# A change to a kernel

A Trainium2 kernel in Tile. Each change is traced through the code before it is run; then its result is given, and at the end why.

## The inputs

From the reference program:

~~~python
kernel_name = 'mk_pixart_resid_d2_seqx_r8_7837e1'
~~~

The reference program's inputs, by name, type and shape:

~~~text
x: float32 [16, 128, 128]
cond_1024: float32 [16, 128]
ctx_1024: float32 [16, 77, 128]
L0_xcond_attn1_wq: float32 [128, 1024]
L0_xcond_attn1_wk: float32 [128, 1024]
L0_xcond_attn1_wv: float32 [128, 1024]
L0_xcond_attn1_wo: float32 [1024, 128]
L0_xcond_attn1_bo: float32 [128]
L0_xcond_attn2_wq: float32 [128, 1024]
L0_xcond_attn2_wk: float32 [128, 1024]
L0_xcond_attn2_wv: float32 [128, 1024]
L0_xcond_attn2_wo: float32 [1024, 128]
L0_xcond_attn2_bo: float32 [128]
L0_xcond_ff_w1: float32 [128, 1024]
L0_xcond_ff_b1: float32 [1024]
L0_xcond_ff_w2: float32 [512, 128]
L0_xcond_ff_b2: float32 [128]
L0_xcond_norm1_w: float32 [128, 256]
L0_xcond_norm1_b: float32 [256]
L0_xcond_norm2_w: float32 [128, 256]
L0_xcond_norm2_b: float32 [256]
L0_xcond_norm3_w: float32 [128, 256]
L0_xcond_norm3_b: float32 [256]
L0_ffn_sg: float32 [352, 128]
L0_ffn_su: float32 [352, 128]
L0_ffn_sd: float32 [128, 352]
L0_ffn_rg: float32 [7, 352, 128]
L0_ffn_ru: float32 [7, 352, 128]
L0_ffn_rd: float32 [7, 128, 352]
L0_ffn_wr: float32 [7, 128]
L0_ffn_rb: float32 [7]
L1_xcond_q_mu: float32 [1, 1, 128]
L1_xcond_q_logsig: float32 [1, 1, 128]
L1_xcond_lnkv_g: float32 [128]
L1_xcond_lnkv_b: float32 [128]
L1_xcond_lnq_g: float32 [128]
L1_xcond_lnq_b: float32 [128]
L1_xcond_lnm_g: float32 [128]
L1_xcond_lnm_b: float32 [128]
L1_xcond_lnp_g: float32 [128]
L1_xcond_lnp_b: float32 [128]
L1_xcond_wk: float32 [128, 128]
L1_xcond_bk: float32 [128]
L1_xcond_wv: float32 [128, 128]
L1_xcond_bv: float32 [128]
L1_xcond_wq: float32 [128, 128]
L1_xcond_bq: float32 [128]
L1_xcond_wu: float32 [128, 128]
L1_xcond_bu: float32 [128]
L1_xcond_w1: float32 [128, 128]
L1_xcond_b1: float32 [128]
L1_xcond_w2: float32 [128, 128]
L1_xcond_b2: float32 [128]
L1_ffn_w_gate: float32 [128, 8]
L1_ffn_b_gate: float32 [8]
L1_ffn_W1: float32 [8, 128, 512]
L1_ffn_b1: float32 [8, 512]
L1_ffn_W2: float32 [8, 512, 128]
L1_ffn_b2: float32 [8, 128]
~~~

## The kernel

This version passes the check below. Parts that the changes do not touch are left out, as marked.

~~~python
import math
from contextlib import ExitStack
import concourse.bass as bass
import concourse.tile as tile
from concourse import mybir
from concourse._compat import with_exitstack
from concourse.ap import dram_disjoint_views
from concourse.masks import make_identity
F32 = mybir.dt.float32
I32 = mybir.dt.int32
AF = mybir.ActivationFunctionType
ALU = mybir.AluOpType
AX = mybir.AxisListType
PSUM = bass.MemoryType.PSUM
P = 128
B = 16
D = 128
NC = 77
H = 16
DH = 64
EX0 = 8
I0 = 352
EX1 = 8
M1 = 512
T_SLOTS = 3
LN_EPS = 1e-5
PARTS = ((0, 12), (12, 4))
WBUFS = 6
WT = 1156
IP = 384
def n_tiles(pairs, ne):
    return (pairs + ne * (P - 1)) // P
C_NORM = 0
C_FFB1 = 6
C_LNKV, C_LNQ, C_LNM = 14, 16, 18
C_BK, C_BV, C_BQ, C_B1S = 20, 21, 22, 23
N_COLS = 24
(R_BO1, R_BO2, R_FFB2, R_QMU, R_QLS, R_LNPG, R_LNPB, R_BU, R_B2S) = range(9)
R_COND = 9
R_SMALL = 25
N_ROWS = 25 * 128 + 23
@with_exitstack
def pixart_kernel(
    ctx: ExitStack,
    tc: tile.TileContext,
    x: bass.AP,
    ctx_tok: bass.AP,
    ctx_feat: bass.AP,
    cond_t: bass.AP,
    cols: bass.AP,
    rows: bass.AP,
    norm_w: bass.AP,
    attn_w: bass.AP,
    glu_w: bass.AP,
    moe0_w: bass.AP,
    slot_w: bass.AP,
    moe1_w: bass.AP,
    gate_w: bass.AP,
    out: bass.AP,
):
    nc = tc.nc
    V, S, G, PE = nc.vector, nc.scalar, nc.gpsimd, nc.tensor
    const = ctx.enter_context(tc.tile_pool(name="const", bufs=1))
    sm = ctx.enter_context(tc.tile_pool(name="sm", bufs=6))
    zp = ctx.enter_context(tc.tile_pool(name="zp", bufs=2))
    att_ctx = ExitStack()
    psS = att_ctx.enter_context(tc.tile_pool(name="psS", bufs=2, space=PSUM))
    psT = att_ctx.enter_context(tc.tile_pool(name="psT", bufs=2, space=PSUM))
    psM = att_ctx.enter_context(tc.tile_pool(name="psM", bufs=2, space=PSUM))
    x0 = const.tile([P, B, D], F32, name="x0")
    r = const.tile([P, B, D], F32, name="r")
    cols_sb = const.tile([P, N_COLS], F32, name="cols_sb")
    condT = const.tile([P, B], F32, name="condT")
    attc = att_ctx.enter_context(tc.tile_pool(name="attc", bufs=1))
    normw = attc.tile([P, 6, D], F32, name="normw")
    ctxT = attc.tile([P, B * NC], F32, name="ctxT")
    brow = const.tile([P, 9, D], F32, name="brow")
    srow = const.tile([P, 23], F32, name="srow")
    gluw = const.tile([P, 12, D], F32, name="gluw")
    slotw = const.tile([P, 6, D], F32, name="slotw")
    gatew = const.tile([P, 15], F32, name="gatew")
    wsh = const.tile([P, 3 * IP], F32, name="wsh")
    xr = x.rearrange("b s d -> s b d")
    dma = nc.sync.dma_start
    wpool = att_ctx.enter_context(tc.tile_pool(name="w", bufs=4))
    def load_w(src, n, name):
        t = wpool.tile([P, n], F32, name=name, tag="w")
        dma(out=t, in_=src)
        return t
    dma(out=x0[:, 0:2, :], in_=xr[:, 0:2, :])
    dma(out=cols_sb, in_=cols)
    dma(out=condT, in_=cond_t)
    dma(out=normw, in_=norm_w.rearrange("p (k d) -> p k d", d=D))
    w_att = [load_w(attn_w[0], 2048, "wa0"), load_w(attn_w[1], 2048, "wa1")]
    dma(out=brow, in_=rows[0, 0 : 9 * D].partition_broadcast(P).rearrange("p (k d) -> p k d", d=D))
    dma(out=srow, in_=rows[0, R_SMALL * D : N_ROWS].partition_broadcast(P))
    for b in range(2, B, 2):
        dma(out=x0[:, b : b + 2, :], in_=xr[:, b : b + 2, :])
    dma(out=ctxT, in_=ctx_feat)
    w_att += [load_w(attn_w[2], 2048, "wa2"), load_w(attn_w[3], 2048, "wa3")]
    dma(out=gluw, in_=glu_w.rearrange("p (k d) -> p k d", d=D))
    dma(out=gatew, in_=gate_w)
    dma(out=wsh, in_=moe0_w[0:P, :])
    dma(out=slotw, in_=slot_w.rearrange("p (k d) -> p k d", d=D))
    dram = ctx.enter_context(tc.tile_pool(name="dram", bufs=1, space=bass.MemoryType.DRAM))
    zero_sb = zp.tile([P, 4, D], F32, name="zero_sb", tag="z")
    G.memset(zero_sb, 0.0)
    def scratch(nm, nt):
        z = dram.tile([nt * P, D], F32, name=f"sorted_z{nm}")
        y = dram.tile([nt * P, D], F32, name=f"sorted_y{nm}")
        for j in range(0, nt, 4):
            n = min(4, nt - j)
            dma(out=z[j * P : (j + n) * P, :].rearrange("(k p) d -> p k d", p=P), in_=zero_sb[:, :n, :])
        return z, y
    ident = const.tile([P, P], F32, name="ident")
    make_identity(nc, ident)
    def col(i, p=P):
        return cols_sb[:p, i : i + 1]
    ada_sc = const.tile([P, 3, B], F32, name="ada_sc")
    ada_sh = const.tile([P, 3, B], F32, name="ada_sh")
    for k in range(3):
        pe = psM.tile([P, 2, B], F32, name=f"ada{k}", tag="mm")
        for j in range(2):
            PE.matmul(pe[:, j, :], lhsT=normw[:, 2 * k + j, :], rhs=condT, start=True, stop=True)
        V.tensor_scalar(ada_sc[:, k, :], pe[:, 0, :], col(C_NORM + 2 * k), 1.0, ALU.add, ALU.add)
        V.tensor_scalar(ada_sh[:, k, :], pe[:, 1, :], col(C_NORM + 2 * k + 1), None, ALU.add)
    mhalf = const.tile([P, 4], F32, name="mhalf")
    G.memset(mhalf, -0.5)
    def small(nm, tag, p, n, lane):
        return sm.tile([P, 4], F32, name=f"{tag}{nm}", tag=f"{tag}{lane}", bufs=6 if lane == "" else 2)[:p, :n]
    def rsqrt(v, p, n, nm, lane):
        y = small(nm, "y", p, n, lane)
        G.tensor_tensor(y, v, mhalf[:p, :n], ALU.pow)
        return y
    def ln_stats(src, p, n, nm, lane="", mean_of="scaled"):
        st = sm.tile([P, 4, 6], F32, name=f"st{nm}", tag=f"st{lane}", bufs=6 if lane == "" else 2)[:p, :n, :]
        for i in range(n):
            V.bn_stats(st[:, i, :], src[:, i, :])
        me, qe, mo, qo = (st[:, :, k] for k in (1, 2, 4, 5))
        dm, mean, q = (small(nm, k, p, n, lane) for k in ("dm", "mv", "qq"))
        if lane != "" and mean_of:
            G.tensor_tensor(mean, me, mo, ALU.add)
            G.tensor_scalar(mean, mean, -0.5 if mean_of == "scaled" else 0.5, None, ALU.mult)
        V.tensor_tensor(dm, me, mo, ALU.subtract)
        V.scalar_tensor_tensor(q, qe, D * LN_EPS, qo, ALU.add, ALU.add)
        V.scalar_tensor_tensor(dm, dm, 0.25, dm, ALU.mult, ALU.mult)
        V.scalar_tensor_tensor(q, q, 1.0 / D, dm, ALU.mult, ALU.add)
        rs = rsqrt(q, p, n, nm, lane)
        if lane != "":
            if mean_of == "scaled":
                G.tensor_tensor(mean, mean, rs, ALU.mult)
            return rs, mean
        V.tensor_tensor(mean, me, mo, ALU.add)
        V.tensor_scalar(mean, mean, 0.5, None, ALU.mult)
        return rs, mean
    def normalize(dst, src, rs, mean, n):
        for i in range(n):
            V.tensor_scalar(
                dst[:, i, :], src[:, i, :], mean[:, i : i + 1], rs[:, i : i + 1], ALU.subtract, ALU.mult
            )
    def scale_shift(dst, src, rs, nmr, n):
        for i in range(n):
            V.tensor_scalar(dst[:, i, :], src[:, i, :], rs[:, i : i + 1], nmr[:, i : i + 1], ALU.mult, ALU.add)
    def t_tag(g):
        return "t"
    def scale_on(dst, src, rs, n, k):
        for i in range(k):
            V.tensor_scalar(dst[:, i, :], src[:, i, :], rs[:, i : i + 1], None, ALU.mult)
        for i in range(k, n):
            S.activation(dst[:, i, :], src[:, i, :], AF.Copy, scale=rs[:, i : i + 1])
    def transpose_n(z, p, n, nm, g=0):
        t = psT.tile([P, 4, P], F32, name=f"t{nm}", tag=t_tag(g))
        for i in range(n):
            PE.transpose(t[:, i, :p], z[:, i, :], ident[:p, :p])
        return t
    def row_add(ap, k, n):
        G.tensor_tensor(ap, ap, brow[:, k, :].unsqueeze(1).to_broadcast([P, n, D]), ALU.add)
    GB = 2
    GT = GB * P
    def attn_prologue(g, ap_):
        ph, gi = divmod(g, B // GB)
        b0 = gi * GB
        rg = r[:, b0 : b0 + GB, :]
        z = zp.tile([P, 4, D], F32, name=f"za{g}", tag="z")
# ... lines 185 to 192 left out
        hT = zp.tile([P, 512], F32, name=f"ha{g}", tag="h")
# ... lines 194 to 200 left out
        nk = P if ph == 0 else NC
        kvT = hT if ph == 0 else ctxT[:, b0 * NC : (b0 + GB) * NC]
        wqk, wvo = w_att[2 * ph], w_att[2 * ph + 1]
        qT = ap_.tile([P, 8, GT], F32, name=f"q{g}", tag="q")
        kT = ap_.tile([P, 8, GT], F32, name=f"k{g}", tag="k")
        v = ap_.tile([P, GB, H, DH], F32, name=f"v{g}", tag="v")
        for dst, src, w0, n in ((qT, hT, 0, GT), (kT, kvT, 1024, GB * nk)):
            for c in range(0, 8, 2):
                pq = psM.tile([P, 2, 256], F32, name=f"pq{g}_{w0}_{c}", tag="mm")
# ... lines 210 to 213 left out
        for i in range(GB):
            for hh in range(2):
                pv = psM.tile([P, 8, DH], F32, name=f"pv{g}_{i}_{hh}", tag="mm")
# ... lines 217 to 221 left out
        return dict(ph=ph, b0=b0, nk=nk, qT=qT, kT=kT, v=v, wo=wvo, g=g)
    def scores(st, i, hg, ap_):
        nk, nm = st["nk"], f"{st['g']}_{i}_{hg}"
        ps = psS.tile([P, 2, 512], F32, name=f"s{nm}", tag="s")
# ... lines 226 to 235 left out
        mx = sm.tile([P, 2, 4], F32, name=f"mx{nm}", tag="mx")
        V.tensor_reduce(mx, pv, AX.X, ALU.max)
        e = ap_.tile([P, 2, 4, P], F32, name=f"e{nm}", tag="e", bufs=4)[:, :, :, :nk]
        V.tensor_tensor(e, pv, mx.unsqueeze(3).to_broadcast([P, 2, 4, nk]), ALU.subtract)
        S.activation(e, e, AF.Exp, scale=1.0 / math.sqrt(DH))
        ri = sm.tile([P, 2, 4], F32, name=f"ri{nm}", tag="ri")
# ... lines 242 to 245 left out
    def attend_t(st, i, hg, e, ap_):
        nk, nm = st["nk"], f"{st['g']}_{i}_{hg}"
        eT = ap_.tile([P, 2, 4, P], F32, name=f"eT{nm}", tag="eT", bufs=3)
        for par in range(2):
            t = psT.tile([P, 4, P], F32, name=f"te{nm}_{par}", tag="t")
            for j in range(4):
                PE.transpose(t[:nk, j, :], e[:, par, j, :], ident)
            (S.copy if par == 0 else V.tensor_copy)(eT[:nk, par], t[:nk])
        return eT
    def attend_v(st, i, hg, eT, oT):
        nk, nm = st["nk"], f"{st['g']}_{i}_{hg}"
        po = psM.tile([P, 4, P], F32, name=f"po{nm}", tag="mm")
        for j in range(4):
            for par in range(2):
                PE.matmul(
                    po[par * DH : (par + 1) * DH, j, :], lhsT=st["v"][:nk, i, 8 * hg + 2 * j + par, :],
                    rhs=eT[:nk, par, j, :], start=True, stop=True,
                )
        (S.copy if hg == 0 else V.tensor_copy)(oT[:, 4 * hg : 4 * hg + 4, :], po)
    def attn_project(st, i, oT):
        b = st["b0"] + i
        y = psM.tile([P, D], F32, name=f"ya{st['g']}_{i}", tag="mm")
        for c in range(8):
            PE.matmul(
                y, lhsT=oT[:, c, :], rhs=st["wo"][:, 1024 + c * D : 1024 + (c + 1) * D],
                start=(c == 0), stop=(c == 7),
            )
        V.tensor_tensor(r[:, b, :], y, r[:, b, :], ALU.add)
    def norm_t(g, nm):
        rg = r[:, 4 * g : 4 * g + 4, :]
        rs, mean = ln_stats(rg, P, 4, nm)
        z = zp.tile([P, 4, D], F32, name=f"z{nm}", tag="z")
        normalize(z, rg, rs, mean, 4)
        return transpose_n(z, P, 4, nm, g)
    def glu_prologue(g):
        t = norm_t(g, f"gl{g}")
        hT = zp.tile([P, 512], F32, name=f"hg{g}", tag="h")
# ... lines 283 to 288 left out
        rg = r[:, 4 * g : 4 * g + 4, :]
# ... lines 290 to 292 left out
    def token_major(y, lhs, rhs, n):
        for t in range(4):
            for c in range(n):
                PE.matmul(
                    y[:, t, :], lhsT=lhs(c)[:, t * P : (t + 1) * P], rhs=rhs(c),
                    start=(c == 0), stop=(c == n - 1),
                )
    NG = 2 * B // GB
    ap_ = att_ctx.enter_context(tc.tile_pool(name="att", bufs=2))
    if True:
# ... lines 303 to 307 left out
        for n, (g, i) in enumerate(units):
# ... lines 309 to 317 left out
            oT = ap_.tile([P, 8, P], F32, name=f"oT{g}_{i}", tag="oT")
# ... lines 319 to 326 left out
    psS = ctx.enter_context(tc.tile_pool(name="psS2", bufs=3, space=PSUM))
    psX = ctx.enter_context(tc.tile_pool(name="psX", bufs=1, space=PSUM))
    psT = psM = ctx.enter_context(tc.tile_pool(name="psL", bufs=1, space=PSUM))
    def t_tag(g):
        return f"mm{g}"
    def wide(nm):
        return psS.tile([P, 512], F32, name=nm, tag="s")
    ph = ctx.enter_context(tc.tile_pool(name="ph", bufs=2))
    wt = ctx.enter_context(tc.tile_pool(name="wt", bufs=WBUFS))
    rt = ctx.enter_context(tc.tile_pool(name="rt", bufs=1))
    slp = ctx.enter_context(tc.tile_pool(name="slp", bufs=1))
    ctxn = slp.tile([NC, B, D], F32, name="ctxn")
    dma(out=ctxn, in_=ctx_tok.rearrange("b n d -> n b d"))
    cb = slp.tile([P, B, D], F32, name="cb")
# ... lines 341 to 344 left out
    def glu_body(g, hT):
        u = ph.tile([P, 4, 512], F32, name=f"u{g}", tag="act")
        for c in range(4):
            ps = {}
            for j in (1, 0):
                ps[j] = wide(f"glu{g}_{c}_{j}")
                PE.matmul(ps[j], lhsT=gluw[:, 4 * j + c, :], rhs=hT, start=True, stop=True)
            ge = ph.tile([P, 512], F32, name=f"ge{g}_{c}", tag="gate")
            S.activation(ge, ps[1], AF.Gelu, bias=col(C_FFB1 + 4 + c))
            V.scalar_tensor_tensor(u[:, c, :], ps[0], col(C_FFB1 + c), ge, ALU.add, ALU.mult)
        y = psX.tile([P, 4, D], F32, name=f"yg{g}", tag="x")
        token_major(y, lambda c: u[:, c, :], lambda c: gluw[:, 8 + c, :], 4)
        rg = r[:, 4 * g : 4 * g + 4, :]
        V.tensor_tensor(rg, y, rg, ALU.add)
    def one_hot_max(lg, ne, nm, oh, lane):
        m = small(nm, "m", P, 4, lane)
        V.tensor_reduce(m, lg, AX.X, ALU.max)
        V.tensor_tensor(oh, lg, m.unsqueeze(2).to_broadcast([P, 4, ne]), ALU.is_equal)
        desc = srow[:, 23 - ne : 23].unsqueeze(1).to_broadcast([P, 4, ne])
        V.tensor_tensor(oh, oh, desc, ALU.mult)
        f = small(nm, "f", P, 4, lane)
        V.tensor_reduce(f, oh, AX.X, ALU.max)
        V.tensor_tensor(oh, oh, f.unsqueeze(2).to_broadcast([P, 4, ne]), ALU.is_equal)
        return m
    def router(i, zT, w0, ne, bias0, nm):
        pl = psM.tile([P, 4, 8], F32, name=f"pl{nm}", tag=t_tag(i))
        for t in range(4):
            PE.matmul(pl[:, t, :ne], lhsT=zT[:, t * P : (t + 1) * P], rhs=gatew[:, w0 : w0 + ne], start=True, stop=True)
        lg = sm.tile([P, 4, 8], F32, name=f"lg{nm}", tag=f"lg{i}", bufs=1)[:, :, :ne]
        V.tensor_tensor(lg, pl[:, :, :ne], srow[:, bias0 : bias0 + ne].unsqueeze(1).to_broadcast([P, 4, ne]), ALU.add)
        return lg
    before = rt.tile([P, P], F32, name="before")
    G.memset(before, 1.0)
    G.affine_select(
        out=before, in_=before, compare_op=ALU.is_gt, fill=0.0, base=0, pattern=[[1, P]], channel_multiplier=-1
    )
    ones = rt.tile([P, P], F32, name="ones")
    G.memset(ones, 1.0)
    NTM = n_tiles(2 * PARTS[0][1] * P, EX0 - 1)
    tile0 = rt.tile([P, NTM], F32, name="tile0")
    G.iota(tile0, pattern=[[P, NTM]], base=0, channel_multiplier=0, allow_small_or_imprecise_dtypes=True)
    w_issue = []
    class Routed:
        def __init__(self, kind, part, ne, nk, w, w0):
            self.nm = nm = f"{kind}{part}_"
            self.part, self.ne, self.nk, self.w, self.w0 = part, ne, nk, w, w0
            self.chained = False
            self.then = None
            self.ws = []
            self.b0, self.nb = PARTS[part]
            nb = self.nb
            self.nt = n_tiles(nk * nb * P, ne)
            self.sz, self.sy = scratch(nm, self.nt)
            self.z = self.tile([P, nb, D], "z")
            self.oh = self.tile([P, nk, nb, ne], "oh")
            self.any = self.tile([P, nb + 1, ne], "any")
            self.cum = self.tile([P, nb + 1, ne], "cum")
            self.wk = self.tile([P, nk, nb], "wk")
            V.memset(self.any[:, nb, :], 0.0)
            V.memset(self.cum[:, 0, :], 0.0)
        def tile(self, shape, tag, dt=F32):
            return rt.tile(shape, dt, name=f"{tag}{self.nm}", tag=f"{tag}{self.part}")
        def group(self, i):
            return slice(4 * i, 4 * i + 4)
        def normed(self, i, nm):
            g = self.b0 // 4 + i
            rg = r[:, 4 * g : 4 * g + 4, :]
            rs, mean = ln_stats(rg, P, 4, nm, g)
            z = self.z[:, self.group(i), :]
            scale_shift(z, rg, rs, mean, 4)
            t = transpose_n(z, P, 4, nm, g)
            zT = rt.tile([P, 512], F32, name=f"zT{nm}", tag="zT", bufs=3)
            S.copy(zT, t.rearrange("p a b -> p (a b)"))
            return zT
        def count(self, i):
            for b in range(4 * i, 4 * i + 4):
                V.tensor_tensor(self.cum[:, b + 1, :], self.cum[:, b, :], self.any[:, b, :], ALU.add)
        def sort(self):
            nm, ne, nk, nt, nb = self.nm, self.ne, self.nk, self.nt, self.nb
            pr = psM.tile([P, nb + 1, ne], F32, name=f"rank{nm}", tag=t_tag(self.b0 // 4))
            PE.matmul(pr, lhsT=before, rhs=self.any, start=True, stop=False)
            PE.matmul(pr, lhsT=ones, rhs=self.cum, start=False, stop=True)
            ci = rt.tile([P, ne], I32, name=f"ci{nm}", tag="ci")
            V.tensor_scalar(ci, pr[:, nb, :], float(P - 1), None, ALU.add)
            V.tensor_scalar(ci, ci, 7, 7, ALU.logical_shift_right, ALU.logical_shift_left)
            sc = [rt.tile([P, 16], F32, name=f"sc{nm}{k}", tag=f"sc{k}") for k in range(4)]
            for t in sc:
                V.memset(t[:, :8], 0.0)
            V.tensor_copy(sc[0][:, 8 : 8 + ne], ci)
            for k in range(3):
                V.tensor_tensor(
                    sc[k + 1][:, 8 : 8 + ne], sc[k][:, 8 : 8 + ne], sc[k][:, 8 - (1 << k) : 8 + ne - (1 << k)], ALU.add
                )
            ends, starts = sc[3][:, 8 : 8 + ne], sc[3][:, 7 : 7 + ne]
            past = rt.tile([P, NTM, 8], F32, name=f"past{nm}", tag="past")[:1, :nt, :ne]
            V.tensor_tensor(
                past, tile0[:1, :nt].unsqueeze(2).to_broadcast([1, nt, ne]),
                ends[:1].unsqueeze(1).to_broadcast([1, nt, ne]), ALU.is_ge,
            )
            te = rt.tile([1, NTM], F32, name=f"te{nm}", tag="te")[:, :nt]
            V.tensor_reduce(te, past, AX.X, ALU.add)
            self.row = self.tile([1, nt], "row", I32)
            V.tensor_scalar(te, te, float(ne - 1), float(P), ALU.min, ALU.mult)
            V.tensor_scalar(self.row, te, float(self.w0), None, ALU.add)
            at = rt.tile([P, nb, ne], F32, name=f"at{nm}", tag="at")
            V.tensor_tensor(at, pr[:, :nb, :], starts.unsqueeze(1).to_broadcast([P, nb, ne]), ALU.add)
            V.tensor_tensor(self.oh, self.oh, at.unsqueeze(1).to_broadcast([P, nk, nb, ne]), ALU.mult)
            sl = rt.tile([P, nk, nb], F32, name=f"sl{nm}", tag="sl")
            V.tensor_reduce(sl, self.oh, AX.X, ALU.add)
            self.slot = self.tile([P, nk * nb], "slot", I32)
            V.tensor_copy(self.slot, sl.rearrange("p k b -> p (k b)"))
        def weights(self):
            j = len(self.ws)
            if j == self.nt:
                if self.then:
                    self.then.weights()
                return
            w = wt.tile([P, WT], F32, name=f"w{self.nm}{j}", tag="w")
            with tc.issue_after(w_issue[-1]) if w_issue else ExitStack():
                row = nc.sync.value_load(
                    self.row[0:1, j : j + 1], min_val=self.w0, max_val=self.w0 + (self.ne - 1) * P
                )
                w_issue.append(dma(out=w[:, : self.w.shape[1]], in_=self.w[bass.ds(row, P), :]).ins)
            self.ws.append(w)
        def scatter(self):
            if not self.chained:
                for _ in range(WBUFS - 1):
                    self.weights()
            nb = self.nb
            views = dram_disjoint_views(self.sz, self.nk * nb)
            for n in range(self.nk * nb):
                G.indirect_dma_start(
                    out=views[n], out_offset=bass.IndirectOffsetOnAxis(ap=self.slot[:, n : n + 1], axis=0),
                    in_=self.z[:, n % nb, :], in_offset=None,
                )
        def tiles(self, up, down):
            nt, zs, zT, acts = self.nt, {}, {}, {}
            def turn(j, t):
                if j % 4 == 0:
                    n = min(4, nt - j)
                    zs[0] = rt.tile([P, 4, D], F32, name=f"zs{self.nm}{j}", tag="zs", bufs=3)
                    dma(
                        out=zs[0][:, :n, :],
                        in_=self.sz[j * P : (j + n) * P, :].rearrange("(k p) d -> p k d", p=P),
                    )
                PE.transpose(t, zs[0][:, j % 4, :], ident)
                zT[j] = ph.tile([P, P], F32, name=f"zTn{self.nm}{j}", tag="zTn", bufs=3)
                S.copy(zT[j], t)
            def finish(j):
                y = psX.tile([P, D], F32, name=f"yn{self.nm}{j}", tag="x")
                ys = ph.tile([P, D], F32, name=f"ys{self.nm}{j}", tag="ysn", bufs=4)
                down(self.ws[j], acts[j], y, ys)
                self.weights()
                nc.scalar.dma_start(out=self.sy[j * P : (j + 1) * P, :], in_=ys)
            turn(0, psX.tile([P, P], F32, name=f"tn{self.nm}", tag="x"))
            for j in range(nt + 1):
                steps = up(self.ws[j], zT[j], f"{self.nm}{j}") if j < nt else None
                if steps:
                    spare = next(steps)
                if j + 1 < nt:
                    turn(j + 1, spare)
                if steps:
                    acts[j] = next(steps)
                if j >= 1:
                    finish(j - 1)
        def combine(self, i):
            for b in range(4 * i, 4 * i + 4):
                for k in range(self.nk):
                    yb = ph.tile([P, D], F32, name=f"yg{self.nm}{b}_{k}", tag="ygn", bufs=4)
                    n = k * self.nb + b
                    G.indirect_dma_start(
                        out=yb, out_offset=None, in_=self.sy,
                        in_offset=bass.IndirectOffsetOnAxis(ap=self.slot[:, n : n + 1], axis=0),
                    )
                    rb = r[:, self.b0 + b, :]
                    V.scalar_tensor_tensor(rb, yb, self.wk[:, k, b : b + 1], rb, ALU.mult, ALU.add)
    def moe0_route(R, i):
        nm, gs, g = f"{R.nm}{i}", R.group(i), R.b0 // 4 + i
        zT = R.normed(i, nm)
        ne = EX0 - 1
        lg = router(g, zT, 0, ne, 0, nm)
        m1 = one_hot_max(lg, ne, f"a{nm}", R.oh[:, 0, gs, :], g)
        oh1, oh2 = R.oh[:, 0, gs, :], R.oh[:, 1, gs, :]
        lg2 = sm.tile([P, 4, 8], F32, name=f"lg2{nm}", tag=f"lg2{g}", bufs=1)[:, :, :ne]
        V.scalar_tensor_tensor(lg2, oh1, -3e38, lg, ALU.mult, ALU.add)
        m2 = one_hot_max(lg2, ne, f"b{nm}", oh2, g)
        V.tensor_tensor(R.any[:, gs, :], oh1, oh2, ALU.add)
        R.count(i)
        th = small(nm, "th", P, 4, g)
        V.tensor_tensor(th, m1, m2, ALU.subtract)
        S.activation(th, th, AF.Tanh, scale=0.5)
        V.tensor_scalar(R.wk[:, 0, gs], th, 0.5, 0.5, ALU.mult, ALU.add)
        V.tensor_scalar(R.wk[:, 1, gs], th, -0.5, 0.5, ALU.mult, ALU.add)
        return zT
    def silu_gate(a, gate, up, nm, n):
        th = ph.tile([P, 512], F32, name=f"th{nm}", tag="gate")[:, :n]
        S.activation(th, gate, AF.Tanh, scale=0.5)
        gs = ph.tile([P, 512], F32, name=f"gs{nm}", tag="gate2")[:, :n]
        V.scalar_tensor_tensor(gs, th, 1.0, gate, ALU.add, ALU.mult)
        V.scalar_tensor_tensor(a, gs, 0.5, up, ALU.mult, ALU.mult)
    def moe0_shared(R, i, zT):
        g = R.b0 // 4 + i
        a = ph.tile([P, 3, 512], F32, name=f"ma{g}", tag="act")
        for c in range(3):
            ps = [wide(f"gu{g}_{c}_{j}") for j in range(2)]
            for j in range(2):
                w = j * IP + c * P
                PE.matmul(ps[j], lhsT=wsh[:, w : w + P], rhs=zT, start=True, stop=True)
            silu_gate(a[:, c, :], ps[0], ps[1], f"s{g}_{c}", 512)
        y = psX.tile([P, 4, D], F32, name=f"ym{g}", tag="x")
        token_major(y, lambda c: a[:, c, :], lambda c: wsh[:, 2 * IP + c * D : 2 * IP + (c + 1) * D], 3)
        rg = r[:, 4 * g : 4 * g + 4, :]
        V.tensor_tensor(rg, y, rg, ALU.add)
    def moe0_up(w, zT, nm):
        ps = []
        for j in range(2):
            ps.append(wide(f"gu{nm}_{j}"))
            for c in range(3):
                k = j * IP + c * P
                PE.matmul(ps[j][:, c * P : (c + 1) * P], lhsT=w[:, k : k + P], rhs=zT, start=True, stop=True)
            if j == 0:
                yield ps[0][:, IP:]
        a = ph.tile([P, IP], F32, name=f"a{nm}", tag="acts", bufs=3)
        silu_gate(a, ps[0][:, :IP], ps[1][:, :IP], nm, IP)
        yield a
    def moe0_down(w, a, y, ys):
        for c in range(3):
            PE.matmul(
                y, lhsT=a[:, c * P : (c + 1) * P], rhs=w[:, 2 * IP + c * D : 2 * IP + (c + 1) * D],
                start=(c == 0), stop=(c == 2),
            )
        S.copy(ys, y)
    W_K, W_V, W_QT, W_U, W_1, W_2 = range(6)
    skT = slp.tile([P, B * NC], F32, name="skT")
    vu = slp.tile([NC, B, D + 1], F32, name="vu")
    slots = slp.tile([P, B, D], F32, name="slots")
    eqs = slp.tile([P, D], F32, name="eqs")
    lc = slp.tile([NC, B], F32, name="lc")
    w1g = slp.tile([P, D], F32, name="w1g")
    center = slp.tile([P, P], F32, name="center")
    b1g = slp.tile([P, 1], F32, name="b1g")
    SC = math.sqrt(D)
    def slot_context(g):
        b0, n = 4 * g, 4 * NC
        cg = ctxn[:, b0 : b0 + 4, :]
        rs, mean = ln_stats(cg, NC, 4, f"c{g}", g)
        z = zp.tile([P, 4, D], F32, name=f"zc{g}", tag="z")[:NC]
        scale_shift(z, cg, rs, mean, 4)
        t = transpose_n(z, NC, 4, f"c{g}", g)
        xT = zp.tile([P, 512], F32, name=f"hc{g}", tag="h")[:, :n]
        V.tensor_scalar(
            xT.rearrange("p (b n) -> p b n", n=NC), t[:, :, :NC], col(C_LNKV), col(C_LNKV + 1), ALU.mult, ALU.add
        )
        pk = psM.tile([P, 512], F32, name=f"pk{g}", tag=t_tag(g))
        PE.matmul(pk[:, :n], lhsT=slotw[:, W_K, :], rhs=xT, start=True, stop=True)
        kT = ph.tile([P, 512], F32, name=f"kT{g}", tag="gate2")[:, :n]
        V.tensor_scalar(kT, pk[:, :n], col(C_BK), -SC, ALU.add, ALU.mult)
        pq = psM.tile([P, 512], F32, name=f"pkq{g}", tag=t_tag(g))
        PE.matmul(pq[:, :n], lhsT=slotw[:, W_QT, :], rhs=kT, start=True, stop=True)
        kq = ph.tile([P, 512], F32, name=f"kq{g}", tag="gate")[:, :n]
        S.copy(kq, pq[:, :n])
        gq = ph.tile([P, 512], F32, name=f"gq{g}", tag="gate")[:, :n]
        V.tensor_scalar(gq, pq[:, :n], col(C_LNQ), None, ALU.mult)
        pg = psM.tile([P, 512], F32, name=f"pkg{g}", tag=t_tag(g))
        PE.matmul(pg[:, :n], lhsT=center, rhs=gq, start=True, stop=True)
        S.copy(skT[:, b0 * NC : b0 * NC + n], pg[:, :n])
        pc = psM.tile([P, 512], F32, name=f"plc{g}", tag=t_tag(g))[:NC, :4]
        for i in range(4):
            tk = slice(i * NC, (i + 1) * NC)
            PE.matmul(pc[:, i : i + 1], lhsT=kT[:, tk], rhs=col(C_BQ), start=True, stop=False)
            PE.matmul(pc[:, i : i + 1], lhsT=kq[:, tk], rhs=col(C_LNQ + 1), start=False, stop=True)
        V.tensor_copy(lc[:, b0 : b0 + 4], pc)
        pv = psM.tile([P, 512], F32, name=f"pvs{g}", tag=t_tag(g))
        PE.matmul(pv[:, :n], lhsT=slotw[:, W_V, :], rhs=xT, start=True, stop=True)
        vT = ph.tile([P, 512], F32, name=f"vT{g}", tag="gate")[:, :n]
        V.tensor_scalar(vT, pv[:, :n], col(C_BV), None, ALU.add)
        pu = psM.tile([P, 4, D], F32, name=f"pu{g}", tag=t_tag(g))
        for i in range(4):
            PE.matmul(pu[:NC, i, :], lhsT=vT[:, i * NC : (i + 1) * NC], rhs=slotw[:, W_U, :], start=True, stop=True)
        V.tensor_tensor(
            vu[:, b0 : b0 + 4, 0:D], pu[:NC], brow[:NC, R_BU, :].unsqueeze(1).to_broadcast([NC, 4, D]), ALU.add
        )
    def slot_prologue():
        G.memset(vu[:, :, D : D + 1], 1.0)
        G.tensor_tensor(cb, cb, brow[:, R_B2S, :].unsqueeze(1).to_broadcast([P, B, D]), ALU.add)
        V.tensor_scalar(center, ident, 1.0 / D, None, ALU.subtract)
        w1 = ph.tile([P, D], F32, name="w1", tag="gate")
        V.tensor_scalar(w1, slotw[:, W_1, :], col(C_LNM), None, ALU.mult)
        pw = psM.tile([P, 512], F32, name="pw1", tag=t_tag(0))[:, :D]
        PE.matmul(pw, lhsT=center, rhs=w1, start=True, stop=True)
        V.tensor_copy(w1g, pw)
        pb = psM.tile([P, 512], F32, name="pb1", tag=t_tag(0))[:, :1]
        PE.matmul(pb, lhsT=slotw[:, W_1, :], rhs=col(C_LNM + 1), start=True, stop=True)
        V.tensor_scalar(b1g, pb, col(C_B1S), None, ALU.add)
        S.activation(eqs, brow[:, R_QLS, :], AF.Exp)
        for g in range(4):
            slot_context(g)
    def slot_init(g):
        sl, rg = slots[:, 4 * g : 4 * g + 4, :], r[:, 4 * g : 4 * g + 4, :]
        rs, mean = ln_stats(rg, P, 4, f"n{g}", g)
        scale_shift(sl, rg, rs, mean, 4)
        V.tensor_tensor(sl, sl, eqs.unsqueeze(1).to_broadcast([P, 4, D]), ALU.mult)
        row_add(sl, R_QMU, 4)
    def work(g, nm, shape=(P, 512)):
        return spool.tile(list(shape), F32, name=nm, tag=f"w{g}")
    def slot_norm_t(g, nm):
        sl = slots[:, 4 * g : 4 * g + 4, :]
        rs, _ = ln_stats(sl, P, 4, nm, g, "")
        z = work(g, f"z{nm}", [P, 4, D])
        scale_on(z, sl, rs, 4, 2)
        t = transpose_n(z, P, 4, nm, g)
        hT = work(g, f"h{nm}")
        S.copy(hT, t.rearrange("p a b -> p (a b)"))
        return hT
    def slot_query(it, g):
        return slot_norm_t(g, f"q{it}_{g}")
    def slot_attend(it, g, qT):
        nm, b0 = f"{it}_{g}", 4 * g
        pl = psM.tile([P, 4, P], F32, name=f"pls{nm}", tag=t_tag(g))[:NC]
# ... lines 664 to 680 left out
    def slot_update(it, g, e):
        nm, b0 = f"{it}_{g}", 4 * g
        for h in range(2):
            pu = psM.tile([P, 2, D + 1], F32, name=f"su{nm}_{h}", tag=t_tag(g))
            for i in range(2):
                k = 2 * h + i
                PE.matmul(pu[:, i, :], lhsT=e[:, k, :], rhs=vu[:, b0 + k, :], start=True, stop=True)
            ri = small(f"{nm}_{h}", "sru", P, 2, g)
            V.reciprocal(ri, pu[:, :, D])
            for i in range(2):
                sl = slots[:, b0 + 2 * h + i, :]
                V.scalar_tensor_tensor(sl, pu[:, i, 0:D], ri[:, i : i + 1], sl, ALU.mult, ALU.add)
    def slot_mlp_in(it, g):
        hT = slot_norm_t(g, f"m{it}_{g}")
        sl = slots[:, 4 * g : 4 * g + 4, :]
        G.tensor_tensor(sl, sl, cb[:, 4 * g : 4 * g + 4, :], ALU.add)
        return hT
    def slot_mlp(it, g, hT):
        nm = f"{it}_{g}"
        sl = slots[:, 4 * g : 4 * g + 4, :]
        p1 = psM.tile([P, 512], F32, name=f"p1{nm}", tag=t_tag(g))
        PE.matmul(p1, lhsT=w1g, rhs=hT, start=True, stop=True)
        ge = work(g, f"sge{nm}")
        S.activation(ge, p1, AF.Gelu, bias=b1g)
        y = psM.tile([P, 4, D], F32, name=f"ys{nm}", tag=t_tag(g))
        yf = y.rearrange("p a d -> p (a d)")
        PE.matmul(yf, lhsT=ident, rhs=sl.rearrange("p a d -> p (a d)"), start=True, stop=False)
        for t in range(4):
            PE.matmul(y[:, t, :], lhsT=ge[:, t * P : (t + 1) * P], rhs=slotw[:, W_2, :], start=False, stop=(t == 3))
        return y
    def slot_close(it, g, y):
        nm = f"p{it}_{g}"
        rs, mean = ln_stats(y, P, 4, nm, g, "plain")
        t = work(g, f"y{nm}", [P, 4, D])
        for i in range(4):
            V.scalar_tensor_tensor(t[:, i, :], y[:, i, :], mean[:, i : i + 1], brow[:, R_LNPG, :], ALU.subtract, ALU.mult)
        for i in range(4):
            sl = slots[:, 4 * g + i, :]
            V.scalar_tensor_tensor(sl, t[:, i, :], rs[:, i : i + 1], brow[:, R_LNPB, :], ALU.mult, ALU.add)
    def moe1_route(R, i):
        nm, gs, g = f"{R.nm}{i}", R.group(i), R.b0 // 4 + i
        zT = R.normed(i, nm)
        lg = router(g, zT, 7, EX1, 7, nm)
        m = one_hot_max(lg, EX1, nm, R.oh[:, 0, gs, :], g)
        V.tensor_copy(R.any[:, gs, :], R.oh[:, 0, gs, :])
        R.count(i)
        ex = sm.tile([P, 4, 8], F32, name=f"ex{nm}", tag=f"lg2{g}", bufs=1)
        V.tensor_tensor(ex, lg, m.unsqueeze(2).to_broadcast([P, 4, EX1]), ALU.subtract)
        S.activation(ex, ex, AF.Exp)
        pm = R.wk[:, 0, gs]
        V.tensor_reduce(pm, ex, AX.X, ALU.add)
        V.reciprocal(pm, pm)
    def moe1_up(w, zT, nm):
        acts = []
        for j in range(2):
            ps = wide(f"h1{nm}_{j}")
            spare = ps[:, 3 * P :]
            for c in range(2):
                k = (2 * j + c) * P
                PE.matmul(ps[:, c * P : (c + 1) * P], lhsT=w[:, k : k + P], rhs=zT, start=True, stop=True)
            a = ph.tile([P, 2, P], F32, name=f"a{nm}_{j}", tag=f"acts{j}", bufs=3)
            for c in range(2):
                src, b1 = ps[:, c * P : (c + 1) * P], 2 * M1 + 2 * j + c
                if j == 0:
                    S.activation(a[:, c, :], src, AF.Relu, bias=w[:, b1 : b1 + 1])
                else:
                    V.tensor_scalar(a[:, c, :], src, w[:, b1 : b1 + 1], 0.0, ALU.add, ALU.max)
                acts.append(a[:, c, :])
            if j == 0:
                yield spare
        yield acts
    def moe1_down(w, a, y, ys):
        for c in range(4):
            PE.matmul(y, lhsT=a[c], rhs=w[:, M1 + c * D : M1 + (c + 1) * D], start=(c == 0), stop=(c == 3))
        V.tensor_tensor(ys, y, w[:, 2 * M1 + 4 : 2 * M1 + 4 + D], ALU.add)
    spool = ctx.enter_context(tc.tile_pool(name="sp", bufs=2))
    outr = out.rearrange("b s d -> s b d")
    def slot_turns(part, ready):
        b0, nb = PARTS[part]
        gs = range(b0 // 4, (b0 + nb) // 4)
        qs, es, hs, ys = {}, {}, {}, {}
        for it in range(T_SLOTS):
            for g in gs:
                if it == 0:
                    ready(g - b0 // 4)
                    slot_init(g)
                qs[g] = slot_query(it, g)
            for g in gs:
                es[g] = slot_attend(it, g, qs[g])
            for g in gs:
                slot_update(it, g, es[g])
                hs[g] = slot_mlp_in(it, g)
            for g in gs:
                ys[g] = slot_mlp(it, g, hs[g])
            for g in gs:
                slot_close(it, g, ys[g])
            yield
        for g in gs:
            rg = r[:, 4 * g : 4 * g + 4, :]
            V.tensor_tensor(rg, rg, slots[:, 4 * g : 4 * g + 4, :], ALU.add)
        yield
    def glu(g):
        if g < 3:
            glu_h[g + 1] = glu_prologue(g + 1)
        glu_body(g, glu_h[g])
    def sort(R, route):
        z = [route(R, i) for i in range(R.nb // 4)]
        R.sort()
        R.scatter()
        return z
    m0 = [Routed("m", p, EX0 - 1, 2, moe0_w, P) for p in range(2)]
    m1 = [Routed("n", p, EX1, 1, moe1_w, 0) for p in range(2)]
    for m in (m0, m1):
        m[0].then, m[1].chained = (m[1], True) if m is m0 else (None, False)
    for g in range(3):
        glu(g)
    zA = sort(m0[0], moe0_route)
    glu(3)
    for i in range(3):
        moe0_shared(m0[0], i, zA[i])
    zB = sort(m0[1], moe0_route)
    m0[0].tiles(moe0_up, moe0_down)
    moe0_shared(m0[1], 0, zB[0])
    m0[1].tiles(moe0_up, moe0_down)
    slot_prologue()
    sA, sB = slot_turns(0, m0[0].combine), slot_turns(1, m0[1].combine)
    for _ in range(T_SLOTS + 1):
        next(sA)
    for _ in range(T_SLOTS + 1):
        next(sB)
    for p in range(2):
        sort(m1[p], moe1_route)
        m1[p].tiles(moe1_up, moe1_down)
    for p in range(2):
        for i in range(PARTS[p][1] // 4):
            m1[p].combine(i)
            b0 = PARTS[p][0] + 4 * i
            dma(out=outr[:, b0 : b0 + 4, :], in_=r[:, b0 : b0 + 4, :])
def _layout(a):
    import numpy as np
    cat = np.concatenate
    def chunks(w):
        return cat(np.split(w, w.shape[0] // P, axis=0), axis=1)
    def column(*vs):
        return cat([v.reshape(-1, P).T for v in vs], axis=1)
    l0, l1 = "L0_xcond_", "L1_xcond_"
    cols = column(
# ... lines 828 to 830 left out
    rows = cat(
        [a[l0 + n].ravel() for n in ("attn1_bo", "attn2_bo", "ff_b2")]
        + [a[l1 + n].ravel() for n in ("q_mu", "q_logsig", "lnp_g", "lnp_b", "bu", "b2")]
        + [a["cond_1024"].ravel(), a["L0_ffn_rb"], a["L1_ffn_b_gate"], np.arange(8, 0, -1, dtype=np.float32)]
    )[None]
    attn = []
    for k in ("attn1_", "attn2_"):
        attn.append(cat([a[l0 + k + "wq"], a[l0 + k + "wk"]], axis=1))
        attn.append(cat([a[l0 + k + "wv"], chunks(a[l0 + k + "wo"])], axis=1))
    f = "L0_ffn_"
    gs = [a[f + "sg"], *a[f + "rg"]]
    us = [a[f + "su"], *a[f + "ru"]]
    ds = [a[f + "sd"], *a[f + "rd"]]
    def wide(w):
        return cat([w, np.zeros((w.shape[0], IP - I0), np.float32)], axis=1)
    moe0 = [cat([wide(g.T), wide(u.T), chunks(wide(d).T)], axis=1) for g, u, d in zip(gs, us, ds)]
    moe1 = [
        cat([w1, chunks(w2), b1.reshape(-1, P).T, np.broadcast_to(b2, (P, D))], axis=1)
        for w1, w2, b1, b2 in zip(*[a["L1_ffn_" + n] for n in ("W1", "W2", "b1", "b2")])
    ]
# ... lines 851 to 865 left out
def kernel(**inputs):
# ... lines 867 to 873 left out
    for name, v in _layout({k: _np.asarray(v) for k, v in inputs.items()}).items():
        v = _np.ascontiguousarray(v)
        arrays[f"in_{name}_dram"] = v
        args.append(nc.dram_tensor(f"in_{name}_dram", v.shape, _mybir.dt.from_np(v.dtype), kind="ExternalInput").ap())
    args.append(nc.dram_tensor("out_0_dram", (B, P, D), _mybir.dt.float32, kind="ExternalOutput").ap())
# ... lines 879 to 883 left out
~~~

## The check

Each version is built for the chip and then run in the instruction-level simulator with its race detector on. The run must end, and the outputs must be finite and agree with the reference within bounds. A version can fail by a data race, a semaphore race, a deadlock, NaN or inf, wrong values, a read of memory that it has not written, or a refusal by the build. The simulator fills memory that was never written with NaN and refuses most reads of bytes that still belong to an earlier tile. Tile gives a tile its slot at its first write; tiles of one tag take their slots in the order in which the code first writes them, while other ready work may be reordered; a deadlock over slots is found when the kernel is built.

## Change 1, to the kernel above

~~~diff
--- before.py
+++ after.py
@@ -27,6 +27,8 @@
 PARTS = ((0, 12), (12, 4))
 WBUFS = 6
 WT = 1156
+ZW = D + 2
+Y_PAD = 2 * max(nb for _, nb in PARTS) * P
 IP = 384
 def n_tiles(pairs, ne):
     return (pairs + ne * (P - 1)) // P
@@ -103,15 +105,23 @@
     dma(out=wsh, in_=moe0_w[0:P, :])
     dma(out=slotw, in_=slot_w.rearrange("p (k d) -> p k d", d=D))
     dram = ctx.enter_context(tc.tile_pool(name="dram", bufs=1, space=bass.MemoryType.DRAM))
-    zero_sb = zp.tile([P, 4, D], F32, name="zero_sb", tag="z")
+    y_row = const.tile([P, Y_PAD // P + n_tiles(Y_PAD, EX0 - 1)], F32, name="y_row")
+    G.iota(
+        y_row, pattern=[[P, y_row.shape[1]]], base=0, channel_multiplier=1, allow_small_or_imprecise_dtypes=True
+    )
+    zero_sb = zp.tile([P, 4, ZW], F32, name="zero_sb", tag="zero", bufs=1)
     G.memset(zero_sb, 0.0)
     def scratch(nm, nt):
-        z = dram.tile([nt * P, D], F32, name=f"sorted_z{nm}")
-        y = dram.tile([nt * P, D], F32, name=f"sorted_y{nm}")
+        z = dram.tile([nt * P, ZW], F32, name=f"sorted_z{nm}")
+        y = dram.tile([Y_PAD + nt * P, D], F32, name=f"result_y{nm}")
         for j in range(0, nt, 4):
             n = min(4, nt - j)
             dma(out=z[j * P : (j + n) * P, :].rearrange("(k p) d -> p k d", p=P), in_=zero_sb[:, :n, :])
+        dma(out=y[0:P, :], in_=zero_sb[:, 0, :D])
         return z, y
+    def aim_unused(z, nt):
+        k0 = Y_PAD // P
+        dma(out=z[:, D].rearrange("(k p) -> p k", p=P), in_=y_row[:, k0 : k0 + nt])
     ident = const.tile([P, P], F32, name="ident")
     make_identity(nc, ident)
     def col(i, p=P):
@@ -383,6 +393,7 @@
     NTM = n_tiles(2 * PARTS[0][1] * P, EX0 - 1)
     tile0 = rt.tile([P, NTM], F32, name="tile0")
     G.iota(tile0, pattern=[[P, NTM]], base=0, channel_multiplier=0, allow_small_or_imprecise_dtypes=True)
+    parts_z = {}
     w_issue = []
     class Routed:
         def __init__(self, kind, part, ne, nk, w, w0):
@@ -395,11 +406,14 @@
             nb = self.nb
             self.nt = n_tiles(nk * nb * P, ne)
             self.sz, self.sy = scratch(nm, self.nt)
-            self.z = self.tile([P, nb, D], "z")
+            if self.nk == 2:
+                z = parts_z[part] = self.tile([P, 2, nb, ZW], "z")
+                V.tensor_copy(z[:, :, :, D], y_row[:, : 2 * nb].rearrange("p (k b) -> p k b", k=2))
+            self.z = parts_z[part]
             self.oh = self.tile([P, nk, nb, ne], "oh")
             self.any = self.tile([P, nb + 1, ne], "any")
             self.cum = self.tile([P, nb + 1, ne], "cum")
-            self.wk = self.tile([P, nk, nb], "wk")
+            self.wk = self.tile([P, nb], "wk")
             V.memset(self.any[:, nb, :], 0.0)
             V.memset(self.cum[:, 0, :], 0.0)
         def tile(self, shape, tag, dt=F32):
@@ -410,11 +424,13 @@
             g = self.b0 // 4 + i
             rg = r[:, 4 * g : 4 * g + 4, :]
             rs, mean = ln_stats(rg, P, 4, nm, g)
-            z = self.z[:, self.group(i), :]
+            z = self.z[:, 0, self.group(i), :D]
             scale_shift(z, rg, rs, mean, 4)
             t = transpose_n(z, P, 4, nm, g)
             zT = rt.tile([P, 512], F32, name=f"zT{nm}", tag="zT", bufs=3)
             S.copy(zT, t.rearrange("p a b -> p (a b)"))
+            if self.nk == 2:
+                G.tensor_copy(self.z[:, 1, self.group(i), :D], z)
             return zT
         def count(self, i):
             for b in range(4 * i, 4 * i + 4):
@@ -471,31 +487,37 @@
                 for _ in range(WBUFS - 1):
                     self.weights()
             nb = self.nb
+            self.wrote = dram_disjoint_views(self.sy, self.nt)
             views = dram_disjoint_views(self.sz, self.nk * nb)
             for n in range(self.nk * nb):
                 G.indirect_dma_start(
                     out=views[n], out_offset=bass.IndirectOffsetOnAxis(ap=self.slot[:, n : n + 1], axis=0),
-                    in_=self.z[:, n % nb, :], in_offset=None,
+                    in_=self.z[:, n // nb, n % nb, :], in_offset=None,
                 )
         def tiles(self, up, down):
-            nt, zs, zT, acts = self.nt, {}, {}, {}
+            nt, zs, zT, acts, to = self.nt, {}, {}, {}, {}
             def turn(j, t):
                 if j % 4 == 0:
                     n = min(4, nt - j)
-                    zs[0] = rt.tile([P, 4, D], F32, name=f"zs{self.nm}{j}", tag="zs", bufs=3)
+                    zs[j // 4] = rt.tile([P, 4, ZW], F32, name=f"zs{self.nm}{j}", tag="zs", bufs=3)
                     dma(
-                        out=zs[0][:, :n, :],
+                        out=zs[j // 4][:, :n, :],
                         in_=self.sz[j * P : (j + n) * P, :].rearrange("(k p) d -> p k d", p=P),
                     )
-                PE.transpose(t, zs[0][:, j % 4, :], ident)
+                    to[j // 4] = rt.tile([P, 4], I32, name=f"to{self.nm}{j}", tag="to", bufs=3)
+                    V.tensor_copy(to[j // 4][:, :n], zs[j // 4][:, :n, D])
+                PE.transpose(t, zs[j // 4][:, j % 4, :D], ident)
                 zT[j] = ph.tile([P, P], F32, name=f"zTn{self.nm}{j}", tag="zTn", bufs=3)
                 S.copy(zT[j], t)
             def finish(j):
                 y = psX.tile([P, D], F32, name=f"yn{self.nm}{j}", tag="x")
                 ys = ph.tile([P, D], F32, name=f"ys{self.nm}{j}", tag="ysn", bufs=4)
-                down(self.ws[j], acts[j], y, ys)
+                down(self.ws[j], acts[j], y, ys, zs[j // 4][:, j % 4, D + 1 : D + 2])
                 self.weights()
-                nc.scalar.dma_start(out=self.sy[j * P : (j + 1) * P, :], in_=ys)
+                G.indirect_dma_start(
+                    out=self.wrote[j], out_offset=bass.IndirectOffsetOnAxis(ap=to[j // 4][:, j % 4 : j % 4 + 1], axis=0),
+                    in_=ys, in_offset=None,
+                )
             turn(0, psX.tile([P, P], F32, name=f"tn{self.nm}", tag="x"))
             for j in range(nt + 1):
                 steps = up(self.ws[j], zT[j], f"{self.nm}{j}") if j < nt else None
@@ -508,16 +530,18 @@
                 if j >= 1:
                     finish(j - 1)
         def combine(self, i):
-            for b in range(4 * i, 4 * i + 4):
-                for k in range(self.nk):
-                    yb = ph.tile([P, D], F32, name=f"yg{self.nm}{b}_{k}", tag="ygn", bufs=4)
-                    n = k * self.nb + b
-                    G.indirect_dma_start(
-                        out=yb, out_offset=None, in_=self.sy,
-                        in_offset=bass.IndirectOffsetOnAxis(ap=self.slot[:, n : n + 1], axis=0),
-                    )
-                    rb = r[:, self.b0 + b, :]
-                    V.scalar_tensor_tensor(rb, yb, self.wk[:, k, b : b + 1], rb, ALU.mult, ALU.add)
+            g = self.b0 // 4 + i
+            for k in range(self.nk):
+                y = ph.tile([P, 4, D], F32, name=f"yg{self.nm}{i}_{k}", tag="ygn", bufs=3)
+                n = (k * self.nb + 4 * i) * P
+                dma(out=y, in_=self.sy[n : n + 4 * P, :].rearrange("(b p) d -> p b d", p=P))
+                if self.nk == 2:
+                    rg = r[:, 4 * g : 4 * g + 4, :]
+                    V.tensor_tensor(rg, rg, y, ALU.add)
+                    continue
+                for j in range(4):
+                    rb = r[:, 4 * g + j, :]
+                    V.scalar_tensor_tensor(rb, y[:, j, :], self.wk[:, 4 * i + j : 4 * i + j + 1], rb, ALU.mult, ALU.add)
     def moe0_route(R, i):
         nm, gs, g = f"{R.nm}{i}", R.group(i), R.b0 // 4 + i
         zT = R.normed(i, nm)
@@ -533,8 +557,8 @@
         th = small(nm, "th", P, 4, g)
         V.tensor_tensor(th, m1, m2, ALU.subtract)
         S.activation(th, th, AF.Tanh, scale=0.5)
-        V.tensor_scalar(R.wk[:, 0, gs], th, 0.5, 0.5, ALU.mult, ALU.add)
-        V.tensor_scalar(R.wk[:, 1, gs], th, -0.5, 0.5, ALU.mult, ALU.add)
+        for k in range(2):
+            V.tensor_scalar(R.z[:, k, gs, D + 1], th, 0.5 - k, 0.5, ALU.mult, ALU.add)
         return zT
     def silu_gate(a, gate, up, nm, n):
         th = ph.tile([P, 512], F32, name=f"th{nm}", tag="gate")[:, :n]
@@ -567,17 +591,17 @@
         a = ph.tile([P, IP], F32, name=f"a{nm}", tag="acts", bufs=3)
         silu_gate(a, ps[0][:, :IP], ps[1][:, :IP], nm, IP)
         yield a
-    def moe0_down(w, a, y, ys):
+    def moe0_down(w, a, y, ys, wk):
         for c in range(3):
             PE.matmul(
                 y, lhsT=a[:, c * P : (c + 1) * P], rhs=w[:, 2 * IP + c * D : 2 * IP + (c + 1) * D],
                 start=(c == 0), stop=(c == 2),
             )
-        S.copy(ys, y)
+        S.activation(ys, y, AF.Copy, scale=wk)
     W_K, W_V, W_QT, W_U, W_1, W_2 = range(6)
     skT = slp.tile([P, B * NC], F32, name="skT")
     vu = slp.tile([NC, B, D + 1], F32, name="vu")
-    slots = slp.tile([P, B, D], F32, name="slots")
+    slots = x0
     eqs = slp.tile([P, D], F32, name="eqs")
     lc = slp.tile([NC, B], F32, name="lc")
     w1g = slp.tile([P, D], F32, name="w1g")
@@ -727,7 +751,7 @@
         ex = sm.tile([P, 4, 8], F32, name=f"ex{nm}", tag=f"lg2{g}", bufs=1)
         V.tensor_tensor(ex, lg, m.unsqueeze(2).to_broadcast([P, 4, EX1]), ALU.subtract)
         S.activation(ex, ex, AF.Exp)
-        pm = R.wk[:, 0, gs]
+        pm = R.wk[:, gs]
         V.tensor_reduce(pm, ex, AX.X, ALU.add)
         V.reciprocal(pm, pm)
     def moe1_up(w, zT, nm):
@@ -749,7 +773,7 @@
             if j == 0:
                 yield spare
         yield acts
-    def moe1_down(w, a, y, ys):
+    def moe1_down(w, a, y, ys, _):
         for c in range(4):
             PE.matmul(y, lhsT=a[c], rhs=w[:, M1 + c * D : M1 + (c + 1) * D], start=(c == 0), stop=(c == 3))
         V.tensor_tensor(ys, y, w[:, 2 * M1 + 4 : 2 * M1 + 4 + D], ALU.add)
@@ -790,6 +814,8 @@
         return z
     m0 = [Routed("m", p, EX0 - 1, 2, moe0_w, P) for p in range(2)]
     m1 = [Routed("n", p, EX1, 1, moe1_w, 0) for p in range(2)]
+    for R in m0 + m1:
+        aim_unused(R.sz, R.nt)
     for m in (m0, m1):
         m[0].then, m[1].chained = (m[1], True) if m is m0 else (None, False)
     for g in range(3):
@@ -800,12 +826,12 @@
         moe0_shared(m0[0], i, zA[i])
     zB = sort(m0[1], moe0_route)
     m0[0].tiles(moe0_up, moe0_down)
-    moe0_shared(m0[1], 0, zB[0])
-    m0[1].tiles(moe0_up, moe0_down)
     slot_prologue()
     sA, sB = slot_turns(0, m0[0].combine), slot_turns(1, m0[1].combine)
     for _ in range(T_SLOTS + 1):
         next(sA)
+    moe0_shared(m0[1], 0, zB[0])
+    m0[1].tiles(moe0_up, moe0_down)
     for _ in range(T_SLOTS + 1):
         next(sB)
     for p in range(2):
~~~

### Trace

1. The hunks, in order.
- Constants: `ZW = 130`, `Y_PAD = 2*12*128 = 3072`.
- Setup: new `y_row` [128, 24+30 = 54] by iota; `zero_sb` widens to [128,4,130] under tag `zero`; `sorted_z` becomes [nt*128,130]; `result_y` becomes [3072+nt*128,128] with rows 0..127 zeroed; new `aim_unused` DMA into column 128 of `sz`.
- `parts_z` dict; `Routed.z` becomes [128,2,nb,130], shared by m0 and m1 of a part; column 128 comes from `y_row`; `wk` becomes [128,nb].
- `normed`: writes `z[:,0,..,:D]`, GpSimd copy into k=1.
- `scatter`: `self.wrote` views of `sy`; source `z[:, n//nb, n%nb, :]`.
- `tiles`: `zs` widens to 130, new I32 tile `to`, the store becomes an indirect scatter.
- `combine`: plain load of 4*128 rows, `ygn` [128,4,128] with bufs 3.
- `moe0_route`: weights go to column 129; `moe0_down` scales by it.
- `slots = x0`; `moe1_route` and `moe1_down` follow the new shapes.
- `aim_unused` is called for all four objects; `moe0_shared(m0[1],..)` and `m0[1].tiles` move after `slot_prologue` and sA.

2. Is the `aim_unused` DMA legal? The line is `dma(out=z[:, D].rearrange("(k p) -> p k", p=P), in_=y_row[:, k0 : k0 + nt])`, with `dma = nc.sync.dma_start`. Tile counts: m0 part 0 (3072+889)//128 = 30, m0 part 1 (1024+889)//128 = 14, m1 part 0 (1536+1016)//128 = 19, m1 part 1 (512+1016)//128 = 11. For nt = 30 the destination element (p,k) lies at (k*128+p)*130+128. Dim 0 steps 130 elements, and the last dim steps 16640 elements with count 30. No two elements are adjacent, so every run is 4 bytes. The Trainium skill, page "DMA: Bandwidth & Descriptors", states that a strided last dim turns into one descriptor per element and tells the author to rearrange so that the last dim is contiguous. The count is 128*30 = 3840 descriptors, 240 per engine, far below the 65,535 limit the same page gives, so the hardware would finish it. Every other DMA in the printed code, before or after the change, has a contiguous last dim of at least 16 elements, apart from `cols` (24) and `gate_w` (15), which are contiguous too. This is the only DMA in the pattern that the page warns against, and it carries no option that asks for such a pattern. The Trainium skill does not say whether `dma_start` refuses it. The risk of a refusal stays open, and it would be met at build time, at `for R in m0 + m1: aim_unused(R.sz, R.nt)`.

3. Row numbers. `y_row[p,c] = 128c + p`, at most 128*53+127 = 6911, exact in fp32. The copy into `z[:,k,b,128]` gives (k*nb+b)*128+p. For part 0: k=0,b=0 gives 0..127; k=1,b=0 gives 1536+p; k=1,b=11 gives 2944+p, top 3071. `combine` reads from `n = (k*nb+4i)*P`: k=1,i=2 gives 2560..3071, laid out `(b p)`, which matches. Unused sorted rows aim at 3072+128k+p, top 3072+3839 = 6911, the last row of `result_y`. Indices within one scatter are unique and in bounds.

4. Are all bytes of `self.z` written before the scatter reads 130 columns? Column 128 comes from the `V.tensor_copy` in `__init__`, columns 0..127 from `scale_shift` and the `G.tensor_copy`, column 129 from `V.tensor_scalar(R.z[:, k, gs, D + 1], th, 0.5 - k, 0.5, ...)`, giving 0.5th+0.5 and -0.5th+0.5 as before. m1 reuses the same tile object: k=0 column 128 is b*128+p, as its `combine` needs, and column 129 is stale but finite and ignored by `moe1_down`. The new GpSimd copy reads bytes that VectorE wrote, a dependency on one tile that Tile tracks.

5. Ordering on `sz` and `sy`. Zero fill, `aim_unused` and the scatters write `sz` in that code order. A padding row keeps zeros, weight 0 and its own dump row. `self.wrote` views are made in `scatter()`, after `dma(out=y[0:P, :], ...)`, in the way `views` follow the zero fill of `sz`. `combine` reads `self.sy` after all `finish` calls. Rows 0..nk*nb*128-1 are each written once by the scatters, since each (k,b,p) has a slot. How `dram_disjoint_views` links views to the parent is not printed; a race here is possible but not shown.

6. Slot lifetimes in `tiles`. `zs[j//4]` now lives until `finish(4q+3)`, issued at j = 4q+4. `turn(4q+4)` was issued at j = 4q+3, so two `zs` and two `to` tiles are live against bufs 3. For the last group of nt = 30, n = 2: `to[7][:, :2]` is written and columns 0, 1 are read at j = 28, 29.

7. Can the reorder deadlock? Tag `zT` (bufs 3): zA0..2 are released by `moe0_shared`, zB[0] is held across sA, and the next `zT` tiles appear only in `sort(m1[p])`. Tag `w` (6 slots): m0[0] prefetches 5; `finish(j)` requests w(j+5) up to j = 24, and j = 25..29 request m0[1]'s w0..w4. These five stay held through sA. Their DMAs wait on m0[0]'s own matmuls and `m0[1].row`, all issued earlier, so the sync-queue loads of `combine` behind them proceed. No printed line of the slot phase takes from `wt`; `slot_attend` is partly left out.

8. `slots = x0`. `slot_init` writes each group before any read. The readers of `x0` lie in the left-out parts of `attn_prologue` and `glu_prologue`, and Tile orders the overwrite after them. The final `rg + slots` reads the same values as before.

9. Space per partition. Added: `rt` z 8192 to 16640 B (+8448), `zs` +96, `to` about 100, `ygn` 2048 to 6144 (+4096), `zero` 2080, `y_row` 216: about 15000 B. Removed: `slots`, 8192 B. Net growth is about 6.8 KiB. The total cannot be formed, because lines 341 to 344 and others are left out, so a lack of space is neither shown nor excluded.

10. New operands. `S.activation(ys, y, AF.Copy, scale=wk)` reads PSUM with a [128,1] fp32 SBUF scale, which ScalarE accepts. The fp32 to I32 copy of whole numbers is exact. GpSimd touches no PSUM tile.

11. Weighing. The arithmetic, indices, first writes and slot counts close. What stays open: the element-wise DMA of step 2, the 6.8 KiB of growth, and the ordering of the `sy` views. The first two would stop the build, on every schedule and before any simulation, so they rank above a possible race. The forecast is a refusal by the build, most likely at the `aim_unused` DMA with its non-contiguous last dim; if the builder accepts that DMA and the space fits, a pass is likely.

Verdict before the run: the build refuses it (chance of passing: 36 in 100).

### Result

The version passed the check.

## Why change 1 passed

A near version read memory that it had not written, or went out of bounds:

~~~text
RuntimeError: Attempt to read data for sbuf tensor zm0__4482 (id: 535) accessed memory that's potentially conflicting with
  - v6_1671 (line 213, id: 228)
  - v14_3743 (line 213, id: 457)
~~~

From that version to this one:

~~~diff
--- before.py
+++ after.py
@@ -28,5 +28,5 @@
 WBUFS = 6
 WT = 1156
-ZW = D + 4
+ZW = D + 2
 Y_PAD = 2 * max(nb for _, nb in PARTS) * P
 IP = 384
@@ -106,18 +106,21 @@
     dma(out=slotw, in_=slot_w.rearrange("p (k d) -> p k d", d=D))
     dram = ctx.enter_context(tc.tile_pool(name="dram", bufs=1, space=bass.MemoryType.DRAM))
-    y_row = const.tile([P, Y_PAD // P + 1], F32, name="y_row")
+    y_row = const.tile([P, Y_PAD // P + n_tiles(Y_PAD, EX0 - 1)], F32, name="y_row")
     G.iota(
-        y_row, pattern=[[P, Y_PAD // P + 1]], base=0, channel_multiplier=1, allow_small_or_imprecise_dtypes=True
+        y_row, pattern=[[P, y_row.shape[1]]], base=0, channel_multiplier=1, allow_small_or_imprecise_dtypes=True
     )
     zero_sb = zp.tile([P, 4, ZW], F32, name="zero_sb", tag="zero", bufs=1)
     G.memset(zero_sb, 0.0)
-    G.tensor_copy(zero_sb[:, :, D], y_row[:, Y_PAD // P :].to_broadcast([P, 4]))
     def scratch(nm, nt):
         z = dram.tile([nt * P, ZW], F32, name=f"sorted_z{nm}")
-        y = dram.tile([Y_PAD + P, D], F32, name=f"result_y{nm}")
+        y = dram.tile([Y_PAD + nt * P, D], F32, name=f"result_y{nm}")
         for j in range(0, nt, 4):
             n = min(4, nt - j)
             dma(out=z[j * P : (j + n) * P, :].rearrange("(k p) d -> p k d", p=P), in_=zero_sb[:, :n, :])
+        dma(out=y[0:P, :], in_=zero_sb[:, 0, :D])
         return z, y
+    def aim_unused(z, nt):
+        k0 = Y_PAD // P
+        dma(out=z[:, D].rearrange("(k p) -> p k", p=P), in_=y_row[:, k0 : k0 + nt])
     ident = const.tile([P, P], F32, name="ident")
     make_identity(nc, ident)
@@ -812,4 +815,6 @@
     m0 = [Routed("m", p, EX0 - 1, 2, moe0_w, P) for p in range(2)]
     m1 = [Routed("n", p, EX1, 1, moe1_w, 0) for p in range(2)]
+    for R in m0 + m1:
+        aim_unused(R.sz, R.nt)
     for m in (m0, m1):
         m[0].then, m[1].chained = (m[1], True) if m is m0 else (None, False)
~~~

The easiest place to break is the scatter source `in_=self.z[:, n // nb, n % nb, :]`, which reads all `ZW` columns of a token row. The checker's rule, from its description and the message: most reads of bytes that the tile has not written, and that still belong to an earlier tile, are refused.

With `ZW = D + 2` all 130 columns have a writer before the first scatter: 0..127 from `scale_shift` and `G.tensor_copy(self.z[:, 1, self.group(i), :D], z)`, 128 from `V.tensor_copy(z[:, :, :, D], ...)`, 129 from `V.tensor_scalar(R.z[:, k, gs, D + 1], ...)`. The m1 objects take the same tile through `parts_z[part]`, so their column 129 counts as written too.

The near version had `ZW = D + 4`, 132 columns, and the same writers, so columns 130 and 131 had none. The message names `zm0__4482`, the `z` tile of m0 part 0, against `v6_1671` and `v14_3743`, attention tiles `v{g}` whose SBUF bytes the later `rt` pool reuses. The message does not name the reading instruction; it is likely the first indirect DMA of `m0[0].scatter()`. The earlier kernel was safe because `z` had `D` columns, all written by `scale_shift`.

The simulator pass settles nothing about the chip; the cost of the element-wise `aim_unused` DMA there is not run.

The trace in hindsight. Steps 2 and 11 went wrong. Step 2 counted 3840 descriptors, 240 per engine, found that "the hardware would finish it", and still left "The risk of a refusal stays open". Step 11 then ranked that unknown first. The assumption was that the page's advice against this DMA's pattern meant a refusal by the build here. The Trainium skill, page "DMA: Bandwidth & Descriptors", says that a strided last dim lowers to one descriptor per element and advises a contiguous one instead; it itself lists a DMA of 2-byte runs that completes within the limit. No printed line showed a refusal, and step 4 had already closed the real risk column by column, so the printed code pointed to a pass.

One slip in step 2: `cols` (24) is no exception to "at least 16 elements"; only `gate_w` (15) is. Step 9 has a unit slip: about 15000 B less 8192 B is about 6800 B, which is about 6.7 KiB, not 6.8.

To carry over. When a tile is widened to carry extra columns through a whole-row DMA, list a writer for every column up to the new width before the first read. A DMA between Tile tiles with a strided last dim, like the one in `aim_unused`, is to be checked against the descriptor limit, and advice about its speed alone is no ground for forecasting a refusal.
